# A change to a kernel

A Trainium2 kernel in raw Bass. Each change is traced through the code before it is run; then its result is given, and at the end why.

## The inputs

From the reference program:

~~~python
kernel_name = 'mk_adaln_d1_jaxref_r2_8bb737'
~~~

The reference program's inputs, by name, type and shape:

~~~text
L0_attn_x: float32 [8, 1024, 512]
L0_attn_time_decay: float32 [512]
L0_attn_time_first: float32 [512]
L0_attn_time_mix_key: float32 [1, 1, 512]
L0_attn_time_mix_value: float32 [1, 1, 512]
L0_attn_time_mix_receptance: float32 [1, 1, 512]
L0_attn_Wk: float32 [512, 512]
L0_attn_Wv: float32 [512, 512]
L0_attn_Wr: float32 [512, 512]
L0_attn_Wo: float32 [512, 512]
L0_attn_bo: float32 [512]
L0_ffn_w_gate: float32 [1408, 512]
L0_ffn_w_up: float32 [1408, 512]
L0_ffn_w_down: float32 [512, 1408]
L0_c: float32 [8, 512]
L0_wmod: float32 [512, 3072]
~~~

## The kernel

This version passes the check below. Parts that the changes do not touch are left out, as marked.

~~~python
import numpy as np
import concourse.bass as bass
from concourse import mybir
from contextlib import ExitStack
B, S, H, I = 8, 1024, 512, 1408
P = 128
BLOCK = 16
TILES = B * S // P
SEQ = S // P
KC = H // P
IC = I // P
CH = 2 * P
HALF = I // 2
NB, NBH = H // BLOCK, HALF // BLOCK
PIECE = HALF // 2
MODS = 6
EPS = 1e-5
SX, SW = 16.0, 256.0
SQ = 32.0
TIE = 1.0 + 2.0 ** -21
TINY = 1e-12
C0 = float(round(1.1 * 2 ** 22))
CS_ROOT = float(np.float32(np.sqrt(0.19 * 2 ** 22)))
FIRST, LOOPED = 2, 7
def rwkv_swiglu_kernel(nc, x, time_decay, time_first, share_k, share_v, share_r, wk, wv, wr, wo, bo,
                       w_gate, w_up, w_down, c, wmod, out, mod_dram):
    nc.disable_value_cache = True
    F32, F16, BF16 = mybir.dt.float32, mybir.dt.float16, mybir.dt.bfloat16
    ALU = mybir.AluOpType
    ACT = mybir.ActivationFunctionType
    AX = mybir.AxisListType
    xt = x.rearrange("b (t p) h -> (b t p) h", p=P)
    ot = out.rearrange("b (t p) h -> (b t p) h", p=P)
    ctx = ExitStack()
    with ctx:
        def sb(name, shape, dt):
            return ctx.enter_context(nc.sbuf_tensor(name, shape, dt))
        def sem(name):
            return ctx.enter_context(nc.semaphore(name))
        w_gu = sb("w_gu", [P, KC, 2, 2, I], F16)
        w_dn = sb("w_dn", [P, 2, IC, H], F16)
        w_pr = sb("w_pr", [P, 4, 2, KC, H], F16)
        tab = sb("tab", [P, 5, H], F32)
        a_mod = sb("a_mod", [P, 2, KC, B], F32)
# ... lines 45 to 49 left out
        id32 = sb("id32", [P, P], F32)
        id16 = sb("id16", [P, P], F16)
        mhalf = sb("mhalf", [P, 1], F32)
        zcol = sb("zcol", [P, 3 * KC], F32)
        xa = sb("xa", [P, 2, H], F32)
        st1 = sb("st1", [P, 16], F32)
        mixed = sb("mixed", [P, 3 * (2 * KC * 3 * P + 2 * KC * P)], F16)
        kin = mixed[:, 0:3 * 2 * KC * 3 * P].rearrange("p (m a k n) -> p m a k n", m=3, a=2, k=KC)
        now = mixed[:, 3 * 2 * KC * 3 * P:].bitcast(F32).rearrange("p (m k n) -> p m k n", m=3, k=KC)
        last_xT = mixed[:, 0:2 * KC * P].rearrange("p (a k n) -> p a k n", a=2, k=KC)
        before = sb("before", [P, 3, KC, P + 1], F32)
        ek = sb("ek", [P, 2, CH], F32)
        ekv = sb("ekv", [P, 2, CH], F32)
        th = sb("th", [P, 2, CH], F32)
        num = sb("num", [P, 2, CH + 1], F32)
        den = sb("den", [P, 2, CH + 1], F32)
        carry = sb("carry", [P, 2, KC], F32)
        rw = sb("rw", [P, 2, 2, KC, CH], F16)
        x2 = sb("x2", [P, 4, H], F32)
        st2 = sb("st2", [P, 16], F32)
        hx = sb("hx", [P, H], F32)
        hxl = sb("hxl", [P, 2, H], F16)
        xT = sb("xT", [P, 2, KC, P], F16)
        tq = sb("tq", [P, HALF], F32)
        fin = sb("fin", [P, H], F32)
        sq = sb("sq", [P, HALF], BF16)
        sqx = sb("sqx", [P, H], BF16)
        nq = sb("nq", [P, HALF], F16)
        sg = sb("sg", [P, 2, PIECE], F32)
        h2 = sb("h2", [P, 2, HALF], F32)
        h2l = sb("h2l", [P, 2, 2, HALF], F16)
        h2T = sb("h2T", [P, 2, IC, P], F16)
        amax = sb("amax", [P, 3, NBH], F32)
        inv = sb("inv", [P, 3, NBH], F32)
        sneg = sb("sneg", [P, 3, NBH], F32)
        shi = sb("shi", [P, 3, NBH], BF16)
        slo = sb("slo", [P, 3, NBH], F16)
        bank = [ctx.enter_context(nc.psum_tensor(f"bank{i}", [P, 512], F32)) for i in range(8)]
        bank16 = [b[:, :].bitcast(F16) for b in bank]
        ps_k, ps_v, ps_r, ps_o, ps_t = bank[4], bank[5], bank[0], bank[6], bank[7]
        ps_inv = [ps_t[:, n * NBH:(n + 1) * NBH] for n in range(3)]
        c_in, mix_in, small_in = sem("c_in"), sem("mix_in"), sem("small_in")
        wmod_in = [sem(f"wmod_in{n}") for n in range(2)]
# ... lines 93 to 101 left out
        wd_in = [sem(f"wd_in{n}") for n in range(2)]
        wd_s, wd_v, wd_p, wd_t = (sem(n) for n in ("wd_s", "wd_v", "wd_p", "wd_t"))
        wd_c = sem("wd_c")
        xa_in = [sem(f"xa_in{n}") for n in range(2)]
        xr_in = [sem(f"xr_in{n}") for n in range(4)]
        tab_in = sem("tab_in")
        gb_in = sem("gb_in")
        stored = [sem(f"stored{n}") for n in range(4)]
        ln1_v, ln1_p, ln1_s, ln1_t = (sem(n) for n in ("ln1_v", "ln1_p", "ln1_s", "ln1_t"))
        hT_s = sem("hT_s")
        mix_v = sem("mix_v")
        kinh_s, kinl_p = sem("kinh_s"), sem("kinl_p")
        kvr_t = sem("kvr_t")
        exp_s = sem("exp_s")
        cin_p, cout_p = sem("cin_p"), sem("cout_p")
        wkv_v = sem("wkv_v")
        rwh_s, rwl_p = sem("rwh_s"), sem("rwl_p")
        o_t, o_v, o_p, o_s = sem("o_t"), sem("o_v"), sem("o_p"), sem("o_s")
        bias_p = sem("bias_p")
        aff_p = sem("aff_p")
        xq_v, xq_s, xq_p = sem("xq_v"), sem("xq_s"), sem("xq_p")
        xt_in = sem("xt_in")
        gu_t, sg_s = sem("gu_t"), sem("sg_s")
        h2_v = sem("h2_v")
        hq_v, hq_s, hq_p = sem("hq_v"), sem("hq_s"), sem("hq_p")
        ht_in = [sem(f"ht_in{n}") for n in range(2)]
        dn_t, fin_v, fin_p = sem("dn_t"), sem("fin_v"), sem("fin_p")
        PER = {ln1_v: 2, ln1_p: 3, ln1_s: 1, ln1_t: 1, hT_s: 25, mix_v: 1, kinh_s: 3, kinl_p: 3,
               kvr_t: 3, exp_s: 2, cin_p: 2, cout_p: 2, wkv_v: 12, rwh_s: 1, rwl_p: 1,
               o_t: 1, o_v: 4, o_p: 3, o_s: 1, aff_p: 2, bias_p: 1, xq_v: 8, xq_s: 1, xq_p: 3, xt_in: 16,
               gu_t: 4, sg_s: 4, h2_v: 4, hq_v: 16, hq_s: 2, hq_p: 6, ht_in[0]: 32, ht_in[1]: 32, dn_t: 1, fin_v: 1, fin_p: 1}
        def apart(eng):
            eng.wait_ge(const_p, 1)
        def reg(eng, value):
            if not isinstance(value, int):
                value = eng.to_reg(value)
                apart(eng)
            return value
        def nth(eng, s, turn, k=None):
            t, j = turn
            per = PER[s]
            value = t * (SEQ * per) + (j * per + (per if k is None else k))
            return reg(eng, value) if eng in (nc.gpsimd, nc.sync) else value
        def came(eng, turn, places):
            t, j = turn
            value = t * (SEQ // places * 16) + (j // places + 1) * 16
            return reg(eng, value) if eng in (nc.gpsimd, nc.sync) else value
        def past(turn):
            return not isinstance(turn[0], int) or turn[1] >= 0
        def count(s, turn, k):
            return turn[0] * (SEQ * PER[s]) + (turn[1] * PER[s] + k)
        def at_seq(seq):
            return slice(seq, seq + 1) if isinstance(seq, int) else bass.ds(seq, 1)
        def tile_of(tiles, turn):
            return tiles[rows_of(turn), :]
        def rows_of(turn):
            t, j = turn
            return slice(j * P, (j + 1) * P) if isinstance(t, int) else bass.ds(t * (SEQ * P) + j * P, P)
        def mod_of(seq):
            return mod_dram[at_seq(seq)]
        def both(ps):
            return ps[:, :].rearrange("p (u n) -> p u n", u=2)
        def transpose_h2(s, part):
            rows = h2l[:, :, :, :].rearrange("p a h n -> p a (h n)")
            for n in range(8 * part, min(8 * part + 8, 2 * IC)):
                at, k, a = (n % 8) * P, n // 2, n % 2
                last = nc.tensor.transpose(bank16[1 + part][:, at:at + P], rows[:, a, k * P:(k + 1) * P], id16[:, :])
            last.then_inc(s, 1)
        def runs(turn):
            t, j = turn
            return not isinstance(t, int) or 0 <= j < TILES
        def fills(turn):
            return -5 <= turn[1] < KC - 5
        def ends(turn):
            return TILES - 4 <= turn[1] < TILES
        def apart_row(turn):
            return ends(later(turn, -1)) and turn[1] % 2 == 1
        def row_place(turn):
            return last_xT if apart_row(turn) else xT
        def later(turn, n):
            return turn[0], turn[1] + n
        def ln1_load(sp, n):
            if past(later(n, -2)):
                sp.wait_ge(ln1_t, nth(sp, ln1_t, later(n, -2)))
            sp.dma_start(xa[:, n[1] % 2, :], tile_of(xt, n)).then_inc(xa_in[n[1] % 2], 16)
        def ln1_stats(dve, n):
            dve.wait_ge(xa_in[n[1] % 2], came(dve, n, 2))
            if past(later(n, -1)):
                dve.wait_ge(ln1_p, nth(dve, ln1_p, later(n, -1)))
            nc.vector.bn_stats(st1[:, 0:6], xa[:, n[1] % 2, :]).then_inc(ln1_v, 1)
            aggregate(dve, st1, ln1_v, count(ln1_v, n, 1))
        def ln1_factors(pool, n):
            pool.wait_ge(ln1_v, nth(pool, ln1_v, n))
            if past(later(n, -1)):
                pool.wait_ge(ln1_s, nth(pool, ln1_s, later(n, -1)))
            norm_factors(pool, st1, ln1_p, lambda k: count(ln1_p, n, k))
        def ln1_normal(act, n):
            act.wait_ge(ln1_p, nth(act, ln1_p, n))
            nc.scalar.activation(xa[:, n[1] % 2, :], xa[:, n[1] % 2, :], ACT.Identity, scale=st1[:, 9:10],
                                 bias=st1[:, 11:12]).then_inc(ln1_s, 1)
        def ln1_transpose(pe, n):
            pe.wait_ge(ln1_s, nth(pe, ln1_s, n))
            if past(later(n, -1)):
                pe.wait_ge(hT_s, nth(pe, hT_s, later(n, -1)))
            for k in range(KC):
                last = nc.tensor.transpose(ps_t[:, k * P:(k + 1) * P], xa[:, n[1] % 2, k * P:(k + 1) * P], id32[:, :])
            last.then_inc(ln1_t, 1)
        def slot(n):
            return 2 if n[1] % 2 else (n[1] // 2) % 2
        def ln1_last(act, n):
            if past(later(n, -1)):
                act.wait_ge(mix_v, nth(act, mix_v, later(n, -1)))
            if n[1] % SEQ == 0:
                nc.scalar.copy(before[:, :, :, 0:1], zcol[:, :].rearrange("p (m k n) -> p m k n", m=3, n=1)).then_inc(hT_s, 1)
            else:
                act.wait_ge(hT_s, nth(act, hT_s, later(n, -1)))
                nc.scalar.copy(before[:, :, :, 0:1], before[:, :, :, P:P + 1]).then_inc(hT_s, 1)
        def ln1_share(act, n, dst, table, m):
            seq = n[0] + n[1] // SEQ
            act.wait_ge(ln1_t, nth(act, ln1_t, n))
            for k in range(KC):
                nc.scalar.activation(dst[:, m, k, :], ps_t[:, k * P:(k + 1) * P], ACT.Identity,
                                     scale=table[:, m, 0, k, at_seq(seq)], bias=table[:, m, 1, k, at_seq(seq)]
                                     ).then_inc(hT_s, 1)
        def ln1_before(act, n, m):
            act.wait_ge(hT_s, nth(act, hT_s, n, 1))
            ln1_share(act, n, before[:, :, :, 1:P + 1], a_before, m)
        def ln1_now(act, n, m):
            if past(later(n, -1)):
                act.wait_ge(kinl_p, nth(act, kinl_p, later(n, -1), m + 1))
            ln1_share(act, n, now, a_now, m)
        def each_step(eng, step):
            for j in range(-5, FIRST):
                step((0, j))
            with eng.Fori(0, LOOPED) as t:
                for j in range(FIRST, FIRST + SEQ):
                    step((t, j))
            for j in range(FIRST + LOOPED * SEQ, TILES + 1):
                step((0, j))
        def plain(v):
            return v.rearrange("p (g i j) -> p g i j", j=BLOCK, i=2)
        def plain_scale(v):
            return v.rearrange("p (g i) -> p g i", i=2).unsqueeze(3).to_broadcast([P, v.shape[1] // 2, 2, BLOCK])
        def to_pairs(v):
            return v.rearrange("p (g j i) -> p g i j", j=BLOCK, i=2)
        def paired(v):
            return v.rearrange("p (g j i) -> p g j i", j=BLOCK, i=2)
        def paired_scale(v):
            return v.rearrange("p (g i) -> p g i", i=2).unsqueeze(2).to_broadcast([P, v.shape[1] // 2, BLOCK, 2])
        def quantise(eng, k, src, raw, sq, nb, slot, hi, lo, s, done, tmp=None, grid=None, ready=None, pairs=False, inv_ps=None):
            n = nb * BLOCK
            tmp, grid = tq[:, 0:n] if tmp is None else tmp, nq[:, 0:n] if grid is None else grid
            a, r = amax[:, slot, 0:nb], (inv[:, slot] if inv_ps is None else inv_ps)[:, 0:nb]
            cols, spread = (paired, paired_scale) if pairs else (plain, plain_scale)
# ... lines 256 to 275 left out
            ins.then_inc(s, 1)
        def square(dst, src):
            return nc.scalar.activation(dst, src, ACT.Square, scale=CS_ROOT)
        def scale_parts(eng, nb, slot, factor, s, done):
            n_, h_, l_ = sneg[:, slot, 0:nb], shi[:, slot, 0:nb], slo[:, slot, 0:nb]
            nc.gpsimd.tensor_scalar(n_, amax[:, slot, 0:nb], -factor / 6.0, -factor * TINY, ALU.mult, ALU.min).then_inc(s, 1)
            eng.wait_ge(s, reg(eng, done(1)))
            nc.gpsimd.tensor_copy(h_, n_).then_inc(s, 1)
            eng.wait_ge(s, reg(eng, done(2)))
            nc.gpsimd.tensor_tensor(l_, n_, h_, ALU.subtract).then_inc(s, 1)
        def flat(v):
            return v[:, :, :].rearrange("p a n -> p (a n)")
# ... lines 288 to 303 left out
        def row_scales(eng, blocks, s, done):
            n_, h_, l_ = sneg_w[:, blocks], shi_w[:, blocks], slo_w[:, blocks]
            nc.gpsimd.tensor_scalar(n_, amax_w[:, blocks], -SW / 6.0, -SW * TINY, ALU.mult, ALU.min).then_inc(s, 1)
            eng.wait_ge(s, done(1))
            nc.gpsimd.tensor_copy(h_, n_).then_inc(s, 1)
            eng.wait_ge(s, done(2))
            nc.gpsimd.tensor_tensor(l_, n_, h_, ALU.subtract).then_inc(s, 1)
        def aggregate(eng, st, s, value):
            eng.wait_ge(s, reg(eng, value))
            nc.vector.bn_aggr(st[:, 6:8], st[:, 0:6]).then_inc(s, 1)
        def norm_factors(eng, st, s, done):
            nc.gpsimd.tensor_scalar(st[:, 8:9], st[:, 7:8], EPS, None, ALU.add).then_inc(s, 1)
            eng.wait_ge(s, reg(eng, done(1)))
            nc.gpsimd.tensor_tensor(st[:, 9:10], st[:, 8:9], mhalf[:, :], ALU.pow).then_inc(s, 1)
            eng.wait_ge(s, reg(eng, done(2)))
            nc.gpsimd.tensor_scalar(st[:, 11:12], st[:, 6:7], st[:, 9:10], -1.0, ALU.mult, ALU.mult).then_inc(s, 1)
# ... lines 320 to 327 left out
        NBW = 2 * NB
# ... lines 329 to 334 left out
        def gu_blocks(j):
            return slice(NBW * (j % 2), NBW * (j % 2) + NBW)
# ... lines 337 to 341 left out
        DOWN, PIECES = slice(0, 2 * NBH), [slice(n * H, min(n * H + H, I)) for n in range(3)]
        down_sq = [bank[1 + n][:, 0:v.stop - v.start] for n, v in enumerate(PIECES)]
        down_inv = bank[3][:, PIECES[2].stop - PIECES[2].start:][:, DOWN]
        MOD_BANK = 7
        MOD_ROW = {1: 0, 2: 1, 4: 2, 8: 3, 9: 4, 10: 5}
        SMALL = 3
        PR_FIRST = 2
        AT_MOD = 1
        def parts_of(j):
            n = 2 * (j - PR_FIRST)
            return (n, n + 1) if 0 <= n < 4 * KC else ()
        def wg_done(j, k, m=1):
            if k == 1:
                return max(8 * j - 3, 1)
            if k < 5:
                return 8 * j + k
            return 8 * j + 2 * (k - 5) + (m + 6 if j < IC - 1 else m + 5)
        def pool_done(j, k):
            return 5 * j + k
        def wd_done(r, k, m=2):
            return 12 * r + (k if k < 5 else 3 * k - 10 + m if k < 7 else k + 4)
        def row_tile(w, r):
            return w[r * P:(r + 1) * P, :]
        def gu_cols(m, half, r):
            cols = w_gu[:, :, :, m, r * P:(r + 1) * P]
            return cols.rearrange("p k a (g j i) -> p (k a) i g j", j=BLOCK, i=2)[:, :, half]
        def gu_psum(m, half):
            return bank16[4 + m][:, :].rearrange("p (t g i j) -> p t i g j", t=2 * KC, j=BLOCK, i=2)[:, :, half]
        def chan(v):
            return v.rearrange("(k p) -> p k", p=P)
        def down_load(sp, r):
            sp.dma_start(down_src[r % 2], row_tile(w_down, r)).then_inc(wd_in[r % 2], 16)
        def set_up_sync(sp):
            def rows(j):
                for m, w in enumerate((w_gate, w_up)):
                    sp.dma_start(gu_src[j % 2][:, m, :], row_tile(w, j)).then_inc(wg_in[2 * (j % 2) + m], 16)
            def modulation_weights(m):
                sp.dma_start(wmod_tile[m % 4], wmod.rearrange("(k p) n -> p k n", p=P)[:, :, m * H:(m + 1) * H]
                             ).then_inc(wmod_in[m % 2], 16)
# ... lines 381 to 422 left out
        def set_up_scalar(act):
# ... lines 424 to 426 left out
            def columns(j):
                for m in range(2):
                    act.wait_ge(wg_t, 2 * j + (m + 1))
                    for half in range(2):
                        nc.scalar.copy(gu_cols(m, half, j), gu_psum(m, half)).then_inc(wg_c, 1)
            def modulation(m):
                act.wait_ge(mod_t, m + 1 if m < 2 else m + 1 + AT_MOD)
                row, src = modrow[(0, 1, 2, 4, 3, 5)[m]], bank[MOD_BANK][0:B, :]
                if m in (3, 4):
                    row, src = to_pairs(row), plain(src)
                if m in (1, 4):
                    nc.scalar.activation(row, src, ACT.Identity, bias=1.0).then_inc(mod_s, 1)
                else:
                    nc.scalar.copy(row, src).then_inc(mod_s, 1)
            for j in range(IC):
                act.wait_ge(wg_v, wg_done(j, 4))
# ... lines 443 to 485 left out
        def link(dve, ins):
            mod_count[0] += 1
            ins.then_inc(mod_v, 1)
            dve.wait_ge(mod_v, mod_count[0])
        def share_tables(dve):
            dve.wait_ge(mod_t, 2 + AT_MOD)
            dve.wait_ge(mix_in, 16 * 3)
            link(dve, nc.vector.tensor_scalar(a_mod[:, :, :, :], bank[MOD_BANK][:, 0:2 * KC * B].rearrange("p (m k b) -> p m k b", m=2, k=KC),
                                              SX, None, ALU.mult))
            for m in range(3):
                link(dve, nc.vector.tensor_tensor(a_now[:, m], a_mod[:, :, :, :],
                                                  mixw[:, m, :].unsqueeze(1).unsqueeze(3).to_broadcast([P, 2, KC, B]), ALU.mult))
            link(dve, nc.vector.tensor_tensor(a_before[:, :, :, :, :].rearrange("p m a k b -> p m (a k b)"),
                                              a_mod[:, :, :, :].rearrange("p a k b -> p (a k b)").unsqueeze(1).to_broadcast([P, 3, 2 * KC * B]),
                                              a_now[:, :, :, :, :].rearrange("p m a k b -> p m (a k b)"), ALU.subtract))
        def modulation_ends(dve):
            dve.wait_ge(small_in, 16 * SMALL)
            dve.wait_ge(mod_s, MODS)
            for m in (2, 5):
                g = modrow[m]
                link(dve, nc.vector.scalar_tensor_tensor(clamp[0], g, -1.0, g, ALU.mult, ALU.max))
                link(dve, nc.vector.tensor_scalar(clamp[0], clamp[0], 0.25, None, ALU.max))
                link(dve, nc.vector.tensor_scalar(clamp[1], g, 0.0, 2.0, ALU.is_ge, ALU.mult))
                link(dve, nc.vector.scalar_tensor_tensor(g, clamp[1], -1.0, clamp[0], ALU.add, ALU.mult))
            link(dve, nc.vector.tensor_tensor(hx[0:B, :], hx[0:B, :], modrow[2], ALU.mult))
        MOD_DONE = AT_MOD + 4 + 9
# ... lines 512 to 552 left out
        def set_up_tensor(pe):
            def transpose_gu(j):
                pe.wait_ge(wg_p, pool_done(j, 5))
                for m in range(2):
                    if j > 0:
                        pe.wait_ge(wg_c, 4 * j - 2 + 2 * m)
                    for k in range(KC):
                        for a in range(2):
                            at, ch = (2 * k + a) * P, m * H + k * P
                            last = nc.tensor.transpose(bank16[4 + m][:, at:at + P], gu_parts[a][:, ch:ch + P], id16[:, :])
                    last.then_inc(wg_t, 1)
            def modulation(m):
# ... lines 565 to 571 left out
                if m == 3:
                    pe.wait_ge(hT_s, nth(pe, hT_s, (0, 0)))
                for k in range(KC):
                    last = nc.tensor.matmul(bank[MOD_BANK][0:B, :], cT[:, k, :], wmod_tile[m % 4][:, k, :],
# ... lines 576 to 602 left out
        with nc.Block() as block:
            @block.sync
            def _(sp):
                set_up_sync(sp)
                def step(g):
# ... lines 608 to 624 left out
                    if runs(n2) and (j + 2) % SEQ == 0:
# ... lines 626 to 629 left out
                        sp.dma_start(tab[:, 0:4, :], mod_of(t + (j + 2) // SEQ)[:, 0:4, :].to_broadcast([P, 4, H])
                                     ).then_inc(tab_in, 16)
                    if runs(g) and j % SEQ == 0:
                        if past(o):
                            sp.wait_ge(fin_v, nth(sp, fin_v, o))
# ... lines 635 to 639 left out
                    def transposes(part, first, end):
                        if runs(g):
                            for a in range(2):
                                sp.wait_ge(hq_v, nth(sp, hq_v, g, 8 * part + 7 + a))
                                sp.dma_start_transpose(h2T[:, a, first:end, :], hidden[:, a, first * P:end * P]
                                                       ).then_inc(ht_in[part], 16)
                    def transpose_row():
                        sp.wait_ge(xq_v, nth(sp, xq_v, n))
                        sp.dma_start_transpose(row_place(n)[:, :, :, :].rearrange("p a k n -> p (a k) n"),
                                               hxl[:, :, :].rearrange("p a n -> p (a n)")).then_inc(xt_in, 16)
                    if runs(n) and ends(g):
                        if apart_row(n) and not apart_row(later(n, -2)):
                            sp.wait_ge(kvr_t, nth(sp, kvr_t, later(n, TILES - 1 - n[1])))
                        else:
                            sp.wait_ge(gu_t, nth(sp, gu_t, later(n, -2)))
                        transpose_row()
                    transposes(0, 0, 5)
                    if runs(o):
                        sp.wait_ge(fin_p, nth(sp, fin_p, o))
                        sp.dma_start(tile_of(ot, o), x2[:, o[1] % 4, :]).then_inc(stored[o[1] % 4], 16)
                    transposes(1, 5, IC)
                    if runs(n) and not ends(g):
                        if runs(g):
                            sp.wait_ge(gu_t, nth(sp, gu_t, g))
                        transpose_row()
                    if j in (-5, -4):
                        r = j + 5
                        sp.wait_ge(wd_v, wd_done(r, 4))
                        down_load(sp, r + 2)
                each_step(sp, step)
# ... lines 670 to 672 left out
            def _(pool):
                set_up_gpsimd(pool)
                def low_inputs(n, inputs):
                    at = slot(n) * P
                    for m in inputs:
                        pool.wait_ge(kinh_s, nth(pool, kinh_s, n, m + 1))
                        nc.gpsimd.tensor_tensor(kin[:, m, 1, :, at:at + P], now[:, m],
                                                kin[:, m, 0, :, at:at + P], ALU.subtract).then_inc(kinl_p, 1)
                def step(g):
                    t, j = g
# ... lines 683 to 696 left out
                    def biased_row():
                        pool.wait_ge(xr_in[n2[1] % 4], came(pool, n2, 4))
                        pool.wait_ge(tab_in, reg(pool, (t + (n2[1] // SEQ + 1)) * 16))
                        nc.gpsimd.tensor_tensor(x2[:, n2[1] % 4, :], x2[:, n2[1] % 4, :], tab[:, 0, :], ALU.add).then_inc(bias_p, 1)
# ... lines 701 to 724 left out
                    if runs(o):
                        pool.wait_ge(fin_v, nth(pool, fin_v, o))
                        nc.gpsimd.tensor_tensor(x2[:, o[1] % 4, :], fin[:, :], x2[:, o[1] % 4, :], ALU.add).then_inc(fin_p, 1)
                    if runs(g):
                        pool.wait_ge(hq_v, nth(pool, hq_v, g, 9))
# ... lines 730 to 749 left out
            def _(act):
                set_up_scalar(act)
                def high_inputs(n, inputs):
                    at = slot(n) * P
                    last = (n[0], n[1] - 2 if n[1] % 2 else n[1] - 3)
                    if past(last):
                        act.wait_ge(kvr_t, nth(act, kvr_t, last))
                    act.wait_ge(mix_v, nth(act, mix_v, n))
                    for m in inputs:
                        nc.scalar.copy(kin[:, m, 0, :, at:at + P], now[:, m]).then_inc(kinh_s, 1)
                def silu(g, i):
                    act.wait_ge(gu_t, nth(act, gu_t, g, i + 1))
                    if i >= 2:
                        act.wait_ge(h2_v, nth(act, h2_v, g, i - 1))
                    nc.scalar.activation(sg[:, i % 2, :], bank[2 * (i % 2)][:, 0:PIECE], ACT.Silu,
                                         scale=1.0 / (SQ * SW)).then_inc(sg_s, 1)
                def square_half(g, m):
                    act.wait_ge(hq_v, nth(act, hq_v, g, 8 * m + 4))
                    square(sq[:, :], h2[:, m, :]).then_inc(hq_s, 1)
                def step(g):
# ... lines 770 to 773 left out
                    if runs(p3):
# ... lines 775 to 779 left out
                        act.wait_ge(wkv_v, nth(act, wkv_v, p3))
                        nc.scalar.copy(rw[:, cp, 0, oc:oc + 2, :], th[:, :, :]).then_inc(rwh_s, 1)
                    if runs(g):
                        silu(g, 1)
                    def down_squares():
                        act.wait_ge(wd_v, wd_done(j + 5, 4))
                        if j > -5:
                            act.wait_ge(wd_c, 3 * (j + 5))
                        for piece, sq_ in zip(PIECES, down_sq):
                            square(sq_, down_row[:, piece]).then_inc(wd_s, 1)
                    if j == -5:
                        down_squares()
                    if runs(n5):
                        high_inputs(n5, (0, 1, 2))
                    if fills(g) and j > -5:
                        down_squares()
                    if runs(g):
                        if ends(g):
                            square_half(g, 0)
                        else:
                            silu(g, 2)
                            square_half(g, 0)
                    if runs(q):
                        ln1_normal(act, q)
                    if runs(n):
                        act.wait_ge(xq_v, nth(act, xq_v, n, 4))
                        square(sqx[:, :], hx[:, :]).then_inc(xq_s, 1)
                    if runs(g):
                        if ends(g):
                            silu(g, 2)
                        silu(g, 3)
                        square_half(g, 1)
                    if j < -1:
                        ln1_last(act, q)
                        for m in range(3):
                            ln1_before(act, q, m)
                    if runs(p4):
                        if past(later(p4, -1)):
                            act.wait_ge(wkv_v, nth(act, wkv_v, later(p4, -1)))
                        act.wait_ge(kvr_t, nth(act, kvr_t, p4, 1))
                        nc.scalar.activation(ek[:, :, :], both(ps_k), ACT.Exp, scale=1.0 / (SX * SW)).then_inc(exp_s, 1)
                    if j < -1:
                        for m in range(3):
                            ln1_now(act, q, m)
                    if runs(p4):
                        if past(later(p4, -1)):
                            act.wait_ge(rwl_p, nth(act, rwl_p, later(p4, -1)))
                        act.wait_ge(kvr_t, nth(act, kvr_t, p4, 3))
                        nc.scalar.activation(th[:, :, :], both(ps_r), ACT.Tanh, scale=0.5 / (SX * SW)).then_inc(exp_s, 1)
                    if runs(q) and j >= -1:
                        ln1_last(act, q)
                        for m in range(3):
                            ln1_before(act, q, m)
                    if runs(n2):
# ... lines 834 to 836 left out
                        nc.scalar.activation(to_pairs(hx[:, :]),
                                             plain(x2[:, n2[1] % 4, :]), ACT.Identity,
                                             scale=st2[:, 9:10], bias=st2[:, 11:12]).then_inc(o_s, 1)
                    if runs(q) and j >= -1:
                        for m in range(3):
                            ln1_now(act, q, m)
                    if fills(g):
                        r = j + 5
                        for n in range(3):
                            act.wait_ge(wd_t, r * 3 + (n + 1))
                            a, z = 4 * n, min(4 * n + 4, IC)
                            nc.scalar.copy(w_dn[:, :, a:z, r * P:(r + 1) * P].rearrange("p a i n -> p i a n"),
                                           bank16[1 + n][:, 0:2 * (z - a) * P].rearrange("p (i a n) -> p i a n", a=2, n=P)
                                           ).then_inc(wd_c, 1)
                each_step(act, step)
            @block.vector
            def _(dve):
                set_up_vector(dve)
                def step(g):
                    t, j = g
                    o, n, n2, p4, n5, q = (later(g, k) for k in (-1, 1, 2, 4, 5, 6))
                    attn = ekv[:, :, :].rearrange("p u n -> p (u n)")
                    def q0(k):
                        quantise(dve, k, h2[:, 0, :], h2[:, 0, :], sq, NBH, 0, h2l[:, 0, 0, :], h2l[:, 1, 0, :],
                                 hq_v, lambda k: count(hq_v, g, k), pairs=True, inv_ps=ps_inv[0], ready=lambda: dve.wait_ge(hq_p, nth(dve, hq_p, g, 3)))
                    def q1(k):
                        quantise(dve, k, h2[:, 1, :], h2[:, 1, :], sq, NBH, 1, h2l[:, 0, 1, :], h2l[:, 1, 1, :],
                                 hq_v, lambda k: count(hq_v, g, 8 + k), pairs=True, inv_ps=ps_inv[1], ready=lambda: dve.wait_ge(hq_p, nth(dve, hq_p, g, 6)))
                    def qx(k):
                        quantise(dve, k, hx[:, :], hx[:, :], sqx, NB, 2, hxl[:, 0, :], hxl[:, 1, :],
                                 xq_v, lambda k: count(xq_v, n, k), pairs=True, inv_ps=ps_inv[2], ready=lambda: dve.wait_ge(xq_p, nth(dve, xq_p, n)))
                    def finish_row():
                        dve.wait_ge(xq_s, nth(dve, xq_s, n))
                        qx(5)
                        qx(6)
                        if past(later(n, -1)):
                            dve.wait_ge(xt_in, nth(dve, xt_in, later(n, -1)))
                        qx(7)
                        qx(8)
                    def finish(o):
                        dve.wait_ge(dn_t, nth(dve, dn_t, o))
                        if past(later(o, -1)):
                            dve.wait_ge(fin_p, nth(dve, fin_p, later(o, -1)))
                        dve.wait_ge(gb_in, (t + (o[1] // SEQ + 1)) * 16)
                        nc.vector.scalar_tensor_tensor(fin[:, :], ps_o[:, :], 1.0 / (SQ * SW), tab[:, 4, :],
                                                   ALU.mult, ALU.mult).then_inc(fin_v, 1)
                    if runs(o) and not ends(o):
                        finish(o)
                    if runs(g):
                        gated(g, 0)
                    if runs(q) and not fills(g):
                        ln1_stats(dve, q)
                    if runs(n5):
                        mix(n5)
                    if fills(g):
                        ln1_stats(dve, q)
                        quantise_down(j + 5)
                    if j == -5:
                        modulation_ends(dve)
                    if runs(g):
                        gated(g, 1)
                        if runs(n5):
                            dve.wait_ge(hT_s, nth(dve, hT_s, n5))
                        dve.wait_ge(h2_v, nth(dve, h2_v, g, 2))
                        for k in range(1, 5):
                            q0(k)
                    if runs(o) and ends(o):
                        finish(o)
                    if runs(n):
                        dve.wait_ge(aff_p, nth(dve, aff_p, n))
                        if runs(n5):
                            dve.wait_ge(hT_s, nth(dve, hT_s, n5))
                        for k in range(1, 5):
                            qx(k)
                    if runs(n) and ends(g):
                        finish_row()
                    if runs(g):
                        dve.wait_ge(hq_s, nth(dve, hq_s, g, 1))
                        if ends(g):
                            gated(g, 2)
                        q0(5)
                        q0(6)
                        if not ends(g):
                            gated(g, 2)
                        if past(later(g, -1)):
# ... lines 922 to 984 left out
                def gated(g, i):
                    half, at = i // 2, (i % 2) * PIECE
                    dve.wait_ge(gu_t, nth(dve, gu_t, g, i + 1))
                    dve.wait_ge(sg_s, nth(dve, sg_s, g, i + 1))
                    nc.vector.scalar_tensor_tensor(h2[:, half, at:at + PIECE], bank[2 * (i % 2) + 1][:, 0:PIECE],
                                                   1.0 / (SQ * SW), sg[:, i % 2, :], ALU.mult, ALU.mult).then_inc(h2_v, 1)
                def mix(n):
                    dve.wait_ge(hT_s, nth(dve, hT_s, n))
                    nc.vector.tensor_tensor(now[:, :, :, :], now[:, :, :, :], before[:, :, :, 0:P], ALU.add).then_inc(mix_v, 1)
                def wkv_product(p):
                    dve.wait_ge(cin_p, nth(dve, cin_p, p))
                    dve.wait_ge(exp_s, nth(dve, exp_s, p, 1))
                    dve.wait_ge(kvr_t, nth(dve, kvr_t, p, 2))
                    nc.vector.scalar_tensor_tensor(ekv[:, :, :], both(ps_v), 0.5 * SQ / (SX * SW), ek[:, :, :],
                                                   ALU.mult, ALU.mult).then_inc(wkv_v, 1)
                def wkv_scan(p, n, u):
                    oc = 2 * (p[1] % 2)
                    s, e = ((num, ekv), (den, ek))[n]
                    if p[1] == 0:
                        dve.wait_ge(silu_s, 4)
                    dve.wait_ge(wkv_v, nth(dve, wkv_v, p, 1))
                    nc.vector.tensor_tensor_scan(s[:, u, 1:CH + 1], decay[:, oc + u:oc + u + 1].to_broadcast([P, CH]),
                                                 e[:, u, :], s[:, u, 0:1], ALU.mult, ALU.add).then_inc(wkv_v, 1)
# ... lines 1008 to 1023 left out
            def _(pe):
                set_up_tensor(pe)
                def products(out, left, right):
                    n = len(left)
                    for k in range(n):
                        for i, (a, b) in enumerate(((0, 0), (0, 1), (1, 0))):
                            last = nc.tensor.matmul(out, left[k][a], right[k][b], start=(k == 0 and i == 0),
                                                    stop=(k == n - 1 and i == 2))
                    return last
# ... lines 1033 to 1046 left out
                def gate_and_up(g, i):
                    if i >= 2:
                        pe.wait_ge(sg_s, nth(pe, sg_s, g, i - 1))
                        pe.wait_ge(h2_v, nth(pe, h2_v, g, i - 1))
                    at = (i // 2) * HALF + (i % 2) * PIECE
                    for w in range(2):
                        last = products(bank[2 * (i % 2) + w][:, 0:PIECE],
                                        [[row_place(g)[:, a, k, :] for a in range(2)] for k in range(KC)],
                                        [[w_gu[:, k, a, w, at:at + PIECE] for a in range(2)] for k in range(KC)])
                    last.then_inc(gu_t, 1)
                def step(g):
# ... lines 1058 to 1062 left out
                    elif runs(g):
                        pe.wait_ge(xt_in, nth(pe, xt_in, g))
                        if j == 0:
                            pe.wait_ge(wd_c, 3 * KC)
# ... lines 1067 to 1074 left out
                    def transpose_tile():
                        if runs(g):
                            pe.wait_ge(hq_v, nth(pe, hq_v, g, 12))
                        if runs(later(g, 1)):
                            pe.wait_ge(xq_v, nth(pe, xq_v, later(g, 1), 4))
                        if j == -5:
                            pe.wait_ge(mod_s, MODS)
                        ln1_transpose(pe, q)
# ... lines 1083 to 1085 left out
                    if runs(p):
# ... lines 1087 to 1094 left out
                        if past(later(p, -1)):
                            pe.wait_ge(wkv_v, nth(pe, wkv_v, later(p, -1), 1))
                        for m, dst in enumerate((ps_k, ps_v, ps_r)):
                            pe.wait_ge(kinh_s, nth(pe, kinh_s, tile, m + 1))
                            pe.wait_ge(kinl_p, nth(pe, kinl_p, tile, m + 1))
                            if m == 2 and runs(g):
                                pe.wait_ge(sg_s, nth(pe, sg_s, g, 3))
                            for u in range(2):
                                ch = (oc + u) * P
                                last = products(dst[:, u * CH:(u + 1) * CH],
                                                [[w_pr[:, m, a, k, ch:ch + P] for a in range(2)] for k in range(KC)],
                                                [[pair[:, m, a, k] for a in range(2)] for k in range(KC)])
                            last.then_inc(kvr_t, 1)
                    if runs(q) and j >= -1:
                        transpose_tile()
                    if fills(g):
                        r = j + 5
                        pe.wait_ge(wd_v, wd_done(r, 8))
                        if r > 0:
                            pe.wait_ge(wd_c, 3 * r)
                        for part in range(3):
                            transpose_h2(wd_t, part)
                    n1 = later(g, 1)
                    if ends(g) and runs(n1):
                        pe.wait_ge(xt_in, nth(pe, xt_in, n1))
                        for i in range(2):
                            pe.wait_ge(h2_v, nth(pe, h2_v, g, i + 3))
# ... lines 1122 to 1127 left out
                def down(g, first, end, part):
                    pe.wait_ge(ht_in[part], nth(pe, ht_in[part], g))
                    for k in range(first, end):
                        for i, (a, b) in enumerate(((0, 0), (0, 1), (1, 0))):
                            last = nc.tensor.matmul(ps_o[:, :], h2T[:, a, k, :], w_dn[:, b, k, :],
                                                    start=(k == 0 and i == 0), stop=(k == IC - 1 and i == 2))
                    if end == IC:
                        last.then_inc(dn_t, 1)
                each_step(pe, step)
_INS = ['L0_attn_x', 'L0_attn_time_decay', 'L0_attn_time_first', 'L0_attn_time_mix_key', 'L0_attn_time_mix_value',
        'L0_attn_time_mix_receptance', 'L0_attn_Wk', 'L0_attn_Wv', 'L0_attn_Wr', 'L0_attn_Wo', 'L0_attn_bo',
        'L0_ffn_w_gate', 'L0_ffn_w_up', 'L0_ffn_w_down', 'L0_c', 'L0_wmod']
_OUTS = [((B, S, H), 'float32')]
def kernel(**inputs):
# ... lines 1142 to 1147 left out
    for name in _INS:
        a = _np.ascontiguousarray(inputs[name])
        arrays[f"in_{name}_dram"] = a
        args.append(nc.dram_tensor(f"in_{name}_dram", a.shape, _mybir.dt.from_np(a.dtype), kind="ExternalInput").ap())
    for i, (shape, dtype) in enumerate(_OUTS):
        dt = _mybir.dt.from_np(_np.dtype(dtype))
        args.append(nc.dram_tensor(f"out_{i}_dram", shape, dt, kind="ExternalOutput").ap())
    args.append(nc.dram_tensor("mod_dram", (B, 5, H), _mybir.dt.float32, kind="Internal").ap())
# ... lines 1156 to 1160 left out
~~~

## The check

Each version is built for the chip and then run in the instruction-level simulator with its race detector on. The run must end, and the outputs must be finite and agree with the reference within bounds. A version can fail by a data race, a semaphore race, a deadlock, NaN or inf, wrong values, a read of memory that it has not written, or a refusal by the build. The simulator fills memory that was never written with NaN and refuses most reads of bytes that still belong to an earlier tile.

## Change 1, to the kernel above

~~~diff
--- before.py
+++ after.py
@@ -22,10 +22,11 @@
 C0 = float(round(1.1 * 2 ** 22))
 CS_ROOT = float(np.float32(np.sqrt(0.19 * 2 ** 22)))
 FIRST, LOOPED = 2, 7
+PLANES = 6
 def rwkv_swiglu_kernel(nc, x, time_decay, time_first, share_k, share_v, share_r, wk, wv, wr, wo, bo,
                        w_gate, w_up, w_down, c, wmod, out, mod_dram):
     nc.disable_value_cache = True
-    F32, F16, BF16 = mybir.dt.float32, mybir.dt.float16, mybir.dt.bfloat16
+    F32, F16, BF16, U16 = mybir.dt.float32, mybir.dt.float16, mybir.dt.bfloat16, mybir.dt.uint16
     ALU = mybir.AluOpType
     ACT = mybir.ActivationFunctionType
     AX = mybir.AxisListType
@@ -72,6 +73,8 @@
         xT = sb("xT", [P, 2, KC, P], F16)
         tq = sb("tq", [P, HALF], F32)
         fin = sb("fin", [P, H], F32)
+        planes = hxl[:, :, :]
+        planes_T = fin[:, :].bitcast(F16).rearrange("p (a n) -> p a n", a=2)
         sq = sb("sq", [P, HALF], BF16)
         sqx = sb("sqx", [P, H], BF16)
         nq = sb("nq", [P, HALF], F16)
@@ -108,6 +111,7 @@
         gb_in = sem("gb_in")
         stored = [sem(f"stored{n}") for n in range(4)]
         ln1_v, ln1_p, ln1_s, ln1_t = (sem(n) for n in ("ln1_v", "ln1_p", "ln1_s", "ln1_t"))
+        split_s, split_in = sem("split_s"), sem("split_in")
         hT_s = sem("hT_s")
         mix_v = sem("mix_v")
         kinh_s, kinl_p = sem("kinh_s"), sem("kinl_p")
@@ -126,7 +130,7 @@
         hq_v, hq_s, hq_p = sem("hq_v"), sem("hq_s"), sem("hq_p")
         ht_in = [sem(f"ht_in{n}") for n in range(2)]
         dn_t, fin_v, fin_p = sem("dn_t"), sem("fin_v"), sem("fin_p")
-        PER = {ln1_v: 2, ln1_p: 3, ln1_s: 1, ln1_t: 1, hT_s: 25, mix_v: 1, kinh_s: 3, kinl_p: 3,
+        PER = {ln1_v: 2, ln1_p: 3, ln1_s: 1, ln1_t: 1, split_s: 1, split_in: 16, hT_s: 25, mix_v: 1, kinh_s: 3, kinl_p: 3,
                kvr_t: 3, exp_s: 2, cin_p: 2, cout_p: 2, wkv_v: 12, rwh_s: 1, rwl_p: 1,
                o_t: 1, o_v: 4, o_p: 3, o_s: 1, aff_p: 2, bias_p: 1, xq_v: 8, xq_s: 1, xq_p: 3, xt_in: 16,
                gu_t: 4, sg_s: 4, h2_v: 4, hq_v: 16, hq_s: 2, hq_p: 6, ht_in[0]: 32, ht_in[1]: 32, dn_t: 1, fin_v: 1, fin_p: 1}
@@ -182,7 +186,10 @@
             return turn[0], turn[1] + n
         def ln1_load(sp, n):
             if past(later(n, -2)):
-                sp.wait_ge(ln1_t, nth(sp, ln1_t, later(n, -2)))
+                if by_planes(later(n, -2)):
+                    sp.wait_ge(hT_s, nth(sp, hT_s, later(n, -2)))
+                else:
+                    sp.wait_ge(ln1_t, nth(sp, ln1_t, later(n, -2)))
             sp.dma_start(xa[:, n[1] % 2, :], tile_of(xt, n)).then_inc(xa_in[n[1] % 2], 16)
         def ln1_stats(dve, n):
             dve.wait_ge(xa_in[n[1] % 2], came(dve, n, 2))
@@ -199,6 +206,25 @@
             act.wait_ge(ln1_p, nth(act, ln1_p, n))
             nc.scalar.activation(xa[:, n[1] % 2, :], xa[:, n[1] % 2, :], ACT.Identity, scale=st1[:, 9:10],
                                  bias=st1[:, 11:12]).then_inc(ln1_s, 1)
+        def by_planes(n):
+            return not isinstance(n[0], int) or n[1] >= PLANES
+        def plane(n):
+            return later(n, -PLANES)
+        def halves(v):
+            return v.bitcast(U16).rearrange("p (n a) -> p a n", a=2)
+        def ln1_split(act, n):
+            act.wait_ge(ln1_s, nth(act, ln1_s, n))
+            act.wait_ge(xt_in, nth(act, xt_in, later(n, -6)))
+            nc.scalar.copy(planes.bitcast(U16), halves(xa[:, n[1] % 2, :])).then_inc(split_s, 1)
+        def ln1_planes(sp, n):
+            sp.wait_ge(split_s, nth(sp, split_s, plane(n)))
+            sp.dma_start_transpose(planes_T.rearrange("p a (k n) -> p (a k) n", n=P),
+                                   planes.rearrange("p a n -> p (a n)")).then_inc(split_in, 16)
+        def ln1_join(act, n):
+            act.wait_ge(split_in, nth(act, split_in, plane(n)))
+            nc.scalar.copy(halves(xa[:, n[1] % 2, :]), planes_T.bitcast(U16)).then_inc(ln1_t, 1)
+        def tile_T(n):
+            return xa[:, n[1] % 2, :] if by_planes(n) else ps_t[:, :]
         def ln1_transpose(pe, n):
             pe.wait_ge(ln1_s, nth(pe, ln1_s, n))
             if past(later(n, -1)):
@@ -220,7 +246,7 @@
             seq = n[0] + n[1] // SEQ
             act.wait_ge(ln1_t, nth(act, ln1_t, n))
             for k in range(KC):
-                nc.scalar.activation(dst[:, m, k, :], ps_t[:, k * P:(k + 1) * P], ACT.Identity,
+                nc.scalar.activation(dst[:, m, k, :], tile_T(n)[:, k * P:(k + 1) * P], ACT.Identity,
                                      scale=table[:, m, 0, k, at_seq(seq)], bias=table[:, m, 1, k, at_seq(seq)]
                                      ).then_inc(hT_s, 1)
         def ln1_before(act, n, m):
@@ -657,6 +683,8 @@
                     if runs(o):
                         sp.wait_ge(fin_p, nth(sp, fin_p, o))
                         sp.dma_start(tile_of(ot, o), x2[:, o[1] % 4, :]).then_inc(stored[o[1] % 4], 16)
+                    if runs(q) and by_planes(q):
+                        ln1_planes(sp, q)
                     transposes(1, 5, IC)
                     if runs(n) and not ends(g):
                         if runs(g):
@@ -808,6 +836,8 @@
                         if ends(g):
                             silu(g, 2)
                         silu(g, 3)
+                        if runs(q) and by_planes(q):
+                            ln1_split(act, q)
                         square_half(g, 1)
                     if j < -1:
                         ln1_last(act, q)
@@ -818,6 +848,8 @@
                             act.wait_ge(wkv_v, nth(act, wkv_v, later(p4, -1)))
                         act.wait_ge(kvr_t, nth(act, kvr_t, p4, 1))
                         nc.scalar.activation(ek[:, :, :], both(ps_k), ACT.Exp, scale=1.0 / (SX * SW)).then_inc(exp_s, 1)
+                    if runs(q) and by_planes(q):
+                        ln1_join(act, q)
                     if j < -1:
                         for m in range(3):
                             ln1_now(act, q, m)
@@ -871,6 +903,8 @@
                         qx(6)
                         if past(later(n, -1)):
                             dve.wait_ge(xt_in, nth(dve, xt_in, later(n, -1)))
+                        if runs(q) and by_planes(q):
+                            dve.wait_ge(split_in, nth(dve, split_in, plane(q)))
                         qx(7)
                         qx(8)
                     def finish(o):
@@ -878,6 +912,8 @@
                         if past(later(o, -1)):
                             dve.wait_ge(fin_p, nth(dve, fin_p, later(o, -1)))
                         dve.wait_ge(gb_in, (t + (o[1] // SEQ + 1)) * 16)
+                        if runs(n5) and by_planes(n5):
+                            dve.wait_ge(ln1_t, nth(dve, ln1_t, n5))
                         nc.vector.scalar_tensor_tensor(fin[:, :], ps_o[:, :], 1.0 / (SQ * SW), tab[:, 4, :],
                                                    ALU.mult, ALU.mult).then_inc(fin_v, 1)
                     if runs(o) and not ends(o):
@@ -895,7 +931,7 @@
                         modulation_ends(dve)
                     if runs(g):
                         gated(g, 1)
-                        if runs(n5):
+                        if runs(n5) and not by_planes(n5):
                             dve.wait_ge(hT_s, nth(dve, hT_s, n5))
                         dve.wait_ge(h2_v, nth(dve, h2_v, g, 2))
                         for k in range(1, 5):
@@ -904,7 +940,7 @@
                         finish(o)
                     if runs(n):
                         dve.wait_ge(aff_p, nth(dve, aff_p, n))
-                        if runs(n5):
+                        if runs(n5) and not by_planes(n5):
                             dve.wait_ge(hT_s, nth(dve, hT_s, n5))
                         for k in range(1, 5):
                             qx(k)
@@ -1105,7 +1141,7 @@
                                                 [[w_pr[:, m, a, k, ch:ch + P] for a in range(2)] for k in range(KC)],
                                                 [[pair[:, m, a, k] for a in range(2)] for k in range(KC)])
                             last.then_inc(kvr_t, 1)
-                    if runs(q) and j >= -1:
+                    if runs(q) and j >= -1 and not by_planes(q):
                         transpose_tile()
                     if fills(g):
                         r = j + 5
~~~

### Trace

1. Hunks in diff order.
- `PLANES = 6`, and a `U16` dtype.
- `planes` names `hxl` (2048 B per partition). `planes_T` names `fin` as F16 [P, 2, 512], also 2048 B.
- New semaphores `split_s` (PER 1) and `split_in` (PER 16).
- `ln1_load` waits for `hT_s` instead of `ln1_t` when tile n-2 goes by planes.
- New helpers: `by_planes`, `plane`, `halves`, `ln1_split`, `ln1_planes`, `ln1_join`, `tile_T`.
- `ln1_share` reads `tile_T(n)`: `xa` for plane tiles, `ps_t` before.
- SP issues `ln1_planes(q)` between the output store and `transposes(1, 5, IC)`.
- ACT splits after `silu(g, 3)` and joins after the Exp of p4.
- DVE gains a `split_in` wait before `qx(7)` and an `ln1_t` wait in `finish`. It loses two `hT_s` waits for plane tiles.
- PE skips `transpose_tile` for plane tiles.

2. Which trips take the new path? q = j+6 on DVE. At j=-1, q=5 and PE still transposes. At j=0, q=6 is the first plane tile, and j=1 gives 7. In the loop j runs from 2 to 9, where `by_planes` returns true because `t` is not an int; the smallest q there is 8. The last trip is t=6, j=9: step 57, q=63. From step 58, `runs(q)` is false. All plane steps have g below 60, so none satisfies `ends(g)`.

3. Counts. `plane(n)` is `later(n, -PLANES)`, which is g. For q=6 the `split_s` target is 1 and `split_in` is 16. For q=7 they are 2 and 32; for q=63, 58 and 928. One split and one 16-increment DMA per step match.
`ln1_t` now has two producers. PE supplies tiles 0 to 5 (counts 1 to 6) and `ln1_join` supplies 7 to 64. Can ACT's seventh arrive before PE's sixth? In step -1 ACT executes `ln1_before` for tile 5, whose `ln1_share` waits for `ln1_t` at 6. The join comes later on ACT behind that wait, so the two producers are ordered and no wait is ambiguous.

4. Data layout. `halves(xa)` views 512 fp32 as 1024 u16 and rearranges `(n a)` to `a n`, so plane 0 is the low half-words and plane 1 the high. The copy goes u16 to u16. The Trainium skill gives ScalarE FP32 internal compute, and integers to 65535 are exact in fp32. The DMA transpose takes [128, 1024] to [128, 8, 128], the form already used for `hxl` into `xT`. Output block (a, k) holds channel on the partition and token on the free axis, and the join puts both halves back into word k*128+token. That equals what `ps_t[:, k * P:(k + 1) * P]` held, so the scale and bias columns still match.

5. Is `hxl` free when ACT writes it? The split waits for `xt_in` of `later(n, -6)`, which is g. That DMA read the row written by the previous step's `finish_row`, and SP issued it after the full `xq_v`. At j=0 it is row 0, transposed in step -1. Then DVE writes `hxl` at `qx(7)` and `qx(8)`, now after `dve.wait_ge(split_in, nth(dve, split_in, plane(q)))`. Where the quantiser writes hi and lo is left out; the existing `xt_in` wait guards the same destination at the same place. The new overlap has the same guard point.

6. Is `fin` free when the DMA writes it? `finish(o)` writes it, and Pool reads it in the add that increments `fin_p`. SP executes `sp.wait_ge(fin_p, nth(sp, fin_p, o))` just before `ln1_planes`. At j=0, o does not run, so no `finish` has written it. In the next step, `finish(o)` waits for `ln1_t` of n5, which is the previous step's q, so the join has read the plane bytes. At j=1, n5 is 6 with target 7. At j=58, n5 is 63 with target 64.
Set-up aliases of `fin` are in lines left out and are not judged.

7. `xa`. Stats read it, `ln1_normal` rewrites it, and the split waits for `ln1_s`. The join waits for `split_in`, itself behind the completed split. `ln1_share` waits for `ln1_t`. The next load into the slot waits for all 25 `hT_s` increments, so the final `ln1_now` reads are complete.

8. Does that wider load wait close a cycle? The call of `ln1_load` in SP's step is left out. If it loads g+7, it waits for tile g+5, finished by ACT in step g-1, which is harmless. If it loaded g+8 ahead of `ln1_planes`, it would wait for tile g+6, whose join needs that later SP instruction. The printed text does not decide. The binding of `q` in SP's step is also left out; nothing printed shows it wrong.

9. Deadlock around the new chain. ACT reaches the split after `silu(g, 3)`, which needs `gu_t` 4 and `h2_v` 2, and after the square of `hx`, which needs `xq_v` 4. DVE produces `h2_v` 2 and `xq_v` 4 before `finish_row`.
SP reaches `ln1_planes` after `transposes(0, 0, 5)`, which needs `hq_v` 8 of g. On DVE, q0(5) and q0(6) precede the part left out. The non-end `finish_row` is also in that part, so its place relative to `q0(8)` is not shown. If it followed, as the order of SP's transposes suggests, no cycle arises.
The start-of-step `finish` wait reaches only into the previous ACT step.

10. Removed waits. DVE's two `hT_s` waits protected `ps_inv` in bank 7 against ACT's reads. Plane tiles do not read bank 7. Also, `mix(n5)` earlier in the same DVE step still waits for the same `hT_s` count. At j=0, n5=5 keeps the explicit wait.
PE loses `hq_v` 12, `xq_v` 4, `ln1_s` and `hT_s` of q-1. These guarded its transpose into bank 7 (`ln1_s` the read of `xa`, the others the write), which is gone. Do its other banks depend on them? `ps_k` and `ps_v` are rewritten after `wkv_v` 1, which follows Exp and the DVE read. `ps_r` waits for `sg_s` 3. The gate's next write of bank 0 follows the Tanh of step g, while the removed `hT_s` covered only step g-1, so it was never that guard.

11. Legality. The transpose is issued from SP, is 2-byte, 128 partitions, lands in SBUF, and shares the one SP stream. The Trainium skill forbids two transposing streams in flight, not successive transposes from SP. ScalarE reads and writes only SBUF here.

12. Could the F16 label raise NaN? Low half-words of fp32 values are arbitrary, so some are NaN or infinity patterns as fp16. Both ACT copies use U16 views, so no arithmetic sees them as floats. Only the DMA carries them as F16, and it moves bytes. Whether the simulator objects to such patterns in a transpose is not shown.

13. Weighing. The riskiest new access is the DMA into `fin`. It is closed before by the `fin_p` wait and after by the `ln1_t` wait in `finish`. Sharing of `hxl` is closed by `xt_in` and `split_in`. Remaining doubts are the F16 bit patterns and SP's unseen load index. No printed line leads to a failure, so the forecast is a pass.

Verdict before the run: it passes the check (chance of passing: 68 in 100).

### Result

The version produced NaN or inf.

~~~text
NonfiniteError: hxl has 2098 nan elements, 1.60064697265625%
~~~

## Trying a fix

Step 12 named the doubt that comes true. `NonfiniteError` counts 2098 NaN elements in `hxl`, which is 1.60064697265625% of its 131072 half-words. About one fp16 pattern in 64 over both planes fits random low half-words. Likely the F16 transpose source triggers it. `planes` and `planes_T` need integer views.

~~~diff
--- before.py
+++ after.py
@@ -74,6 +74,6 @@
         tq = sb("tq", [P, HALF], F32)
         fin = sb("fin", [P, H], F32)
-        planes = hxl[:, :, :]
-        planes_T = fin[:, :].bitcast(F16).rearrange("p (a n) -> p a n", a=2)
+        planes = hxl[:, :, :].bitcast(U16)
+        planes_T = fin[:, :].bitcast(U16).rearrange("p (a n) -> p a n", a=2)
         sq = sb("sq", [P, HALF], BF16)
         sqx = sb("sqx", [P, H], BF16)
@@ -216,5 +216,5 @@
             act.wait_ge(ln1_s, nth(act, ln1_s, n))
             act.wait_ge(xt_in, nth(act, xt_in, later(n, -6)))
-            nc.scalar.copy(planes.bitcast(U16), halves(xa[:, n[1] % 2, :])).then_inc(split_s, 1)
+            nc.scalar.copy(planes, halves(xa[:, n[1] % 2, :])).then_inc(split_s, 1)
         def ln1_planes(sp, n):
             sp.wait_ge(split_s, nth(sp, split_s, plane(n)))
@@ -223,5 +223,5 @@
         def ln1_join(act, n):
             act.wait_ge(split_in, nth(act, split_in, plane(n)))
-            nc.scalar.copy(halves(xa[:, n[1] % 2, :]), planes_T.bitcast(U16)).then_inc(ln1_t, 1)
+            nc.scalar.copy(halves(xa[:, n[1] % 2, :]), planes_T).then_inc(ln1_t, 1)
         def tile_T(n):
             return xa[:, n[1] % 2, :] if by_planes(n) else ps_t[:, :]
~~~

The split, the transpose and the join now all treat the half-words as uint16, where no bit pattern is NaN. Bytes, addresses, sizes and semaphore counts stay the same. The main risk is that the transpose is documented for bf16 and fp16, so the build may refuse uint16. A check by the declared dtype of `hxl`, or a fault behind the first in SP's unseen load order, could also remain. Chance of passing: 70 in 100.

The patched version passed the check.

The run confirms that uint16 labels on the transpose's operands are enough: `hxl` is still declared F16 and `fin` F32, and the check passes. The build took the uint16 transpose, and the feared second fault did not show. Source and destination were relabelled together, so neither is proven alone. Bytes and waits are as before, and the instructions differ only in the dtype named on the transpose's operands, so the patch only quiets the check and keeps the change whole; the patched version was not run on a chip.

## Why change 1 failed

The rule comes from the check, which fails a version on NaN and looks at an operand through the dtype it is accessed as, as the two runs bear out. Before the change `hxl` served the F16 results of the quantiser, and tiles crossed the PE as whole fp32 words into `ps_t`, so no raw half of an fp32 word was labelled a float. Both ACT copies were U16 to U16 already, and the transpose had the same 2-byte dtype on both sides, so it did not cast.

The trace in hindsight. Step 12 reached the cause and dropped it: "Only the DMA carries them as F16, and it moves bytes. Whether the simulator objects to such patterns in a transpose is not shown." Step 13 then counted that as a remaining doubt beneath a pass. Its sentence "No printed line leads to a failure" was false: the printed `sp.dma_start_transpose` in `ln1_planes` reads `planes`, which is `hxl` as F16, and so presents the raw halves as floats. It also ranked the DMA into `fin` as the riskiest access, while the fault was in the read of `hxl`. It was assumed that a float label on a mover is harmless to the check, although the check names "NaN or inf" as a failure and does not limit it to the outputs.

The printed code allowed the sum. `halves` sends 65536 low half-words per tile into the buffer, and roughly 1 in 32 is a NaN pattern, so the first split makes about two thousand: a near certainty once float operands are examined.

Step 11 passed the transpose as 2-byte. The Trainium skill's page "DMA: Bandwidth & Descriptors" names bf16 and fp16 as the 2-byte dtypes on the ucode-transpose path, so the U16 form of the patched version rests on the build and the simulator; on a chip it is not run. The counts in steps 2 and 3 hold.

To carry over. When a change puts raw bit pieces of wider values into a buffer, check the dtype of every operand that touches it, movers included. Low half-words of fp32 seen as F16 give NaN patterns in about 1 of 32, which a checker for non-finite values can refuse even where no arithmetic reads them.
